# A change to a kernel

A Trainium2 kernel in Tile. Each change is traced through the code before it is run; then its result is given, and at the end why.

## The inputs

From the reference program:

~~~python
kernel_name = 'mk_xattn_seq_d4_seqx_r4_0c78a6'
~~~

The reference program's inputs, by name, type and shape:

~~~text
x: float32 [8, 256, 512]
ctx_2048: float32 [8, 256, 512]
mask_BxS2_bf1: bool [8, 256]
mask_Bx1xSxS2_ff0: float32 [8, 1, 256, 256]
L0_xattn_ln1_w: float32 [512]
L0_xattn_ln1_b: float32 [512]
L0_xattn_q_w: float32 [512, 512]
L0_xattn_q_b: float32 [512]
L0_xattn_k_w: float32 [512, 512]
L0_xattn_k_b: float32 [512]
L0_xattn_v_w: float32 [512, 512]
L0_xattn_v_b: float32 [512]
L0_xattn_cproj_w: float32 [512, 512]
L0_xattn_cproj_b: float32 [512]
L0_xattn_ln2_w: float32 [512]
L0_xattn_ln2_b: float32 [512]
L0_xattn_fc_w: float32 [512, 2048]
L0_xattn_fc_b: float32 [2048]
L0_xattn_proj_w: float32 [2048, 512]
L0_xattn_proj_b: float32 [512]
L1_xattn_w_q: float32 [512, 512]
L1_xattn_w_k: float32 [512, 512]
L1_xattn_w_v: float32 [512, 512]
L1_xattn_w_o: float32 [512, 512]
L1_xattn_alpha: float32 []
L2_xattn_Wq: float32 [512, 512]
L2_xattn_bq: float32 [512]
L2_xattn_Wk: float32 [512, 128]
L2_xattn_bk: float32 [128]
L2_xattn_Wv: float32 [512, 128]
L2_xattn_bv: float32 [128]
L2_xattn_Wo: float32 [512, 512]
L2_xattn_bo: float32 [512]
L2_xattn_gamma: float32 [512]
L2_xattn_beta: float32 [512]
L3_xattn_Wq: float32 [512, 512]
L3_xattn_Wk: float32 [512, 512]
L3_xattn_Wv: float32 [512, 512]
L3_xattn_Wo: float32 [512, 512]
L3_xattn_ln_gamma: float32 [512]
L3_xattn_ln_beta: float32 [512]
L3_xattn_gate: float32 [1]
~~~

## The kernel

This version passes the check below. Parts that the changes do not touch are left out, as marked.

~~~python
from contextlib import ExitStack
import concourse.bass as bass
import concourse.tile as tile
from concourse import mybir
from concourse.masks import make_identity
from concourse._compat import with_exitstack
F = mybir.dt.float32
R = mybir.dt.float32r
U8 = mybir.dt.uint8
AF = mybir.ActivationFunctionType
ALU = mybir.AluOpType
AX = mybir.AxisListType
PSUM = bass.MemoryType.PSUM
STAGE = 4
P = 128
D = 512
PASSES = ((0, 0), (0, 1), (1, 0))
MMUS = 1.0 / 2400.0
B0, B0E = 6.2, 9.0
B2, B3 = 13, 5.0
LEAD = 4
N3, NFA = 0, 4
PRIO = 100
BURST = 4000
EL2 = 18.0
GA, GC = 0.044715, 0.7978845608028654
COLS = [
    ("qb0", 4), ("kb0", 4), ("vb0", 4), ("l1w", 4), ("l1b", 4), ("l2w", 4), ("l2b", 4),
    ("fcb", 16), ("bq2", 4), ("bk2", 1), ("lng", 4), ("lnb", 4),
]
COFF = {}
_o = 0
for _n, _c in COLS:
    COFF[_n] = (_o, _c)
    _o += _c
NCOL = _o
ROWS = ["cproj_b", "proj_b", "bo2", "g2", "b2", "bv2r"]
WORDS = dict(a=2048, b=1024, c=512)
def S(s):
    o = []
    for p in s.split(","):
        k, r = p[0], p[1:].split("-")
        o += [f"{k}{i}" for i in range(int(r[0]), int(r[-1]) + 1)]
    return o
SMALL = dict(sm1=8, st6=4, negm=3, mhl3=3, mhl=2, mx=2, mT=3)
C0_SB = dict(wk="a0-1", wv="a6-7", wq="a8-9", xs="a2-5", x8="a10-11", stg="b0-2", nat="b3-6", vo="b7-8,b11",
             h="b9-10", xt="c0-3", bc="c4-5", m="c6-9")
A0_SB = dict(stack="a12-15", wc="a0-1", w8="a2-5", x8="a10-11", at="a6-7", stg="b3,b4,b6",
             P="b5,b0-2", V="b12,b11", vo="b7", nat="b8,b9", h="b10", hc="c0-3", xt="c4-7", pa="c8-9", bc="c10")
FA_SB = dict(fw="a8-9", pw="a2-3", gs="a4-5", ys="a10-11", stg="b3,b4,b6", hl="c0-3", hr="b7-8", xt="c0-3", x32="c4-7", bc="b9")
FF_SB = dict(fw="a8-9,a12-13", pw="a2-3,a14-15", gs="a4-5,a0-1", ys="a10-11", stg="b3,b4,b12,b1", hl="b10,b5",
             hr="b6,b11,b7,b8", xt="c0-1,c5-7,c9", bc="c10")
L_SB = dict(wq="a12-13", wo="a0-1", ws="a8-9,a2", x8="a4-5,a3", es="a6", cp="a7", at="a10-11", stack="a14-15",
            ks="b0,b1", P="b2,b6,b7", nat="b3,b4", h="b5,b10,b9,b8", am="b11,b12", nd="c0-1,c4", xt="c2", p1="c3",
            bc="c5-7", V="c8,c10,c9")
L3_SB = dict(L_SB, wk="a8-9", wv="a2,a7", x8="a4-5", st5="a3", vo="b3,b4", V="b11,b12",
             xt="c2", x32="c3,c9", pa="c8,c10")
ALLP = list(range(8))
PH_PS = dict(pp=[0, 1, 2], sm=[3, 4], st=[5, 6], av=[7])
@with_exitstack
def tile_xattn_stack(
    ctx: ExitStack,
    tc: tile.TileContext,
    x: bass.AP,
    ctxn: bass.AP,
    ctxT: bass.AP,
# ... lines 67 to 91 left out
):
    nc = tc.nc
    NTOK = x.shape[0]
    NB = NTOK // 256
    NG = NB // 2
    ctx.enter_context(nc.allow_non_contiguous_dma(reason="small strided loads"))
    const = ctx.enter_context(tc.tile_pool(name="const", bufs=1))
    pool = ctx.enter_context(tc.tile_pool(name="slots", bufs=1, reuse_waits="tile"))
    banks = ctx.enter_context(tc.tile_pool(name="banks", bufs=1, space=PSUM, reuse_waits="tile"))
    uid = [0]
    used = {}
    def nm(s):
        uid[0] += 1
        return f"{s}_{uid[0]}"
    class Phase:
        def __init__(self, sb, ps):
            self.sb = {k: S(v) for k, v in sb.items()}
            self.ps = ps
        def _next(self, ring):
            k = tuple(ring)
            used[k] = used.get(k, -1) + 1
            return ring[used[k] % len(ring)]
        def T(self, shape, dt, tag):
            shape = list(shape)
            if tag in SMALL:
                return pool.tile(shape, dt, tag=tag, bufs=SMALL[tag], name=nm(tag))
            s = self._next(self.sb[tag])
            words = WORDS[s[0]]
            t = pool.tile([P, words], dt, tag=s, bufs=1, name=nm(tag))
            n = 1
            for d in shape[1:]:
                n *= d
            assert n <= words, (tag, s, shape)
            t = t[: shape[0], :n]
            if len(shape) > 2:
                names = [f"d{i}" for i in range(1, len(shape))]
                t = t.rearrange(
                    f"p ({' '.join(names)}) -> p {' '.join(names)}", **{k: d for k, d in zip(names[1:], shape[2:])}
                )
            return t
        def T8(self, tag="x8"):
            t = self.T([P, 2, 2, 2, 256], R, tag)
            return [t[:, 0], t[:, 1]]
        def PS(self, tag):
            b = self._next(self.ps[tag])
            return banks.tile([P, D], F, tag=f"bank{b}", bufs=1, name=nm(tag))
    def dram(shape, name):
        return tc.dram_tile(shape, F, name=nm(name))
    def fp(ap):
        return ap.bitcast(F)
    ident = const.tile([P, P], F, name="ident")
    make_identity(nc, ident)
    ones32 = const.tile([P, 32], F, name="ones32")
    nc.gpsimd.memset(ones32, 1.0)
    mhalf = const.tile([P, 4], F, name="mhalf")
    nc.gpsimd.memset(mhalf, -0.5)
    def split(stg, w, scale=None, lo=None):
        lo = lo or nc.gpsimd
        if scale is None:
            nc.scalar.copy(w[:, 0], stg)
            lo.tensor_tensor(w[:, 1], stg, fp(w[:, 0]), ALU.subtract)
        else:
            nc.scalar.activation(w[:, 0], stg, AF.Copy, scale=scale)
            nc.vector.scalar_tensor_tensor(w[:, 1], stg, scale, fp(w[:, 0]), ALU.mult, ALU.subtract)
    def load_w(ph, src, tag, scale=None, lo=None, stag="stg"):
        ws = []
        v = src.rearrange("(i k p) n -> i p k n", k=2, p=P)
        n = src.shape[1]
        for i in range(v.shape[0]):
            stg = ph.T([P, 2, n], F, stag)
            nc.sync.dma_start(out=stg, in_=v[i])
            w = ph.T([P, 2, 2, n], R, tag)
            split(stg, w, scale, lo)
            ws.append(w)
        return ws
    def load_hl(ph, drs, tag):
        ws = []
        for d in drs:
            w = ph.T([P, 2, 2, D], R, tag)
            nc.sync.dma_start(out=fp(w), in_=d)
            ws.append(w)
        return ws
    def sel(ws, j, kc):
        return ws[kc // 2][:, j, kc % 2, :]
    def feat_mm(pt, ws, ft, xs, n=D):
# ... lines 177 to 188 left out
    def tok_mm(pt, xs, tt, ws, n=D):
        k = 0
        for kc in range(4):
            for xj, wj in PASSES:
                nc.tensor.matmul(
                    pt[:, :n],
                    lhsT=sel(xs, xj, kc)[:, tt * P : (tt + 1) * P],
                    rhs=sel(ws, wj, kc),
                    start=(k == 0),
                    stop=(k == 11),
                )
                k += 1
        return 12 * n * MMUS
    def run(gen):
        for _ in gen:
            pass
# ... lines 205 to 208 left out
        live = [True, True]
# ... lines 210 to 218 left out
    class Fillers:
        def __init__(self):
            self.q = []
            self.now = 0.0
            self.acc = 0.0
            self.step = 0
        def add(self, gen, hot=False):
            e = [gen, 0.0]
            if hot:
                self.q.insert(sum(1 for x in self.q if x[2]), e + [True])
            else:
                self.q.append(e + [False])
            return gen
        def tick(self, us, budget):
            self.now += us
            self.acc = min(self.acc + budget, 8.0)
            while self.acc > 0.0 and self.one():
                pass
        def one(self):
            for e in self.q:
                if e[1] <= self.now:
                    self.adv(e)
                    return True
            return False
        def adv(self, e):
            try:
                c = next(e[0])
            except StopIteration:
                self.q.remove(e)
                return
            if c < 0.0:
                e[1] = self.now - c
            else:
                self.now += c
                self.acc -= c
        def until(self, cond):
            n = 0
            while not cond():
                self.adv(self.q[0])
                n += 1
                assert n < 9000
        def drain(self):
            while self.q:
                if not self.one():
                    self.now = min(e[1] for e in self.q)
# ... lines 264 to 277 left out
    def to_feat(ph, tiles, w=None, b=None, tag="x8"):
        n = len(tiles)
        N = n * P
        m = 4 // n
        xs = ph.T8(tag) if n == 2 else [ph.T([P, 2, 2, N], R, tag) for _ in range(2)]
# ... lines 283 to 301 left out
        return xs
    def feat_out(ph, b, xs, wq, qd, biases):
        g, bb = divmod(b, 2)
        for f2 in range(2):
# ... lines 306 to 328 left out
        def free(self):
            free_h.append(self.slot)
    def load_pair(ph, src, tag="h"):
        if ph.sb[tag][0][0] == "b":
            t = ph.T([P, 2, D], F, tag)
            nc.sync.dma_start(out=t, in_=src)
            return [t[:, 0], t[:, 1]]
        ts = []
        for i in range(2):
            t = ph.T([P, D], F, tag)
            nc.sync.dma_start(out=t, in_=src[:, i])
            ts.append(t)
        return ts
    class Lazy:
        def __init__(self, ph):
            self.ph, self.t = ph, None
        def __getitem__(self, i):
            if self.t is None:
                self.t = self.ph.T8("at")
            return self.t[i]
    free_h = []
    def take_pair(ph, src):
        s = free_h.pop(0)
        t = pool.tile([P, WORDS[s[0]]], F, tag=s, bufs=1, name=nm("h"))[:, : 2 * D].rearrange("p (i d) -> p i d", i=2)
        nc.sync.dma_start(out=t, in_=src)
        r = Pair([t[:, 0], t[:, 1]])
        r.slot = s
        return r
    def nat_d(name):
        return [[dram([2, 2, P, 256], name) for _ in range(4)] for _ in range(NG)]
    xp = x.rearrange("(b i p) d -> b p i d", i=2, p=P)
    cp_ = ctxn.rearrange("(b i p) d -> b p i d", i=2, p=P)
    outp = out.rearrange("(b i p) d -> b p i d", i=2, p=P)
    hd = [dram([P, 2, D], "hd") for _ in range(NB)]
    h1d = [dram([P, 2, D], "h1d") for _ in range(NB)]
    h2d = [dram([P, 2, D], "h2d") for _ in range(NB)]
    k0d, q0d, k3d, q3d = (nat_d(n) for n in ("k0d", "q0d", "k3d", "q3d"))
    v0d = [dram([P, 2, D], "v0d") for _ in range(NB)]
    v3d = [dram([P, 2, D], "v3d") for _ in range(NB)]
    q2d = [[dram([2, 96, 4, 256], "q2d") for _ in range(2)] for _ in range(NB)]
    k2d = [dram([96, 4, 2, 256], "k2d") for _ in range(4)]
    avd = [[dram([P, D], "avd") for _ in range(4)] for _ in range(NB)]
    med = [dram([P, 2, 2, D], "med") for _ in range(2)]
    wkvd = dram([P, 2, 2, D], "wkvd")
    mnd = [dram([P, 2, 2, D], "mnd") for _ in range(2)]
    ph1 = Phase(C0_SB, dict(pp=ALLP))
    def load_ctx(ph, g):
        xs = []
        v = ctxT[:, g * D : (g + 1) * D].rearrange("(i k p) n -> i p k n", k=2, p=P)
        for i in range(2):
            stg = ph.T([P, 2, D], F, "stg")
            nc.sync.dma_start(out=stg, in_=v[i])
            t = ph.T([P, 2, 2, D], R, "xs")
            split(stg, t, None, nc.vector)
            xs.append(t)
        return xs
    wk = load_w(ph1, wk0, "wk")
    xs0 = load_ctx(ph1, 0)
    colst = const.tile([P, NCOL], F, name="colst")
    nc.sync.dma_start(out=colst, in_=cols_in)
    scal = const.tile([P, 2], F, name="scal")
# ... lines 390 to 394 left out
    mb0 = ph1.T([NB, 256], R, "m")
    nc.vector.tensor_scalar(mb0, mrow, 1.0, 2.0**100, ALU.subtract, ALU.mult)
    anyv = const.tile([NB, 1], F, name="anyv")
    nc.vector.tensor_reduce(anyv, mrow, AX.X, ALU.max)
    anyv_d = dram([NB, 1], "anyv_d")
    nc.sync.dma_start(out=anyv_d, in_=anyv)
    anyb = const.tile([P, NB], F, name="anyb")
    nc.sync.dma_start(out=anyb, in_=anyv_d.rearrange("b o -> o b").to_broadcast([P, NB]))
    mrow_d = dram([NB, 256], "mrow_d")
    nc.sync.dma_start(out=mrow_d, in_=mrow)
    mb0_d = dram([NB, 256], "mb0_d")
    nc.sync.dma_start(out=mb0_d, in_=fp(mb0))
    def cols(name):
        o, n = COFF[name]
        return colst[:, o : o + n]
    def col(name, i):
        return cols(name)[:, i : i + 1]
    def bcrow(ph, name):
        t = ph.T([P, D], F, "bc")
        i = ROWS.index(name)
        nc.sync.dma_start(out=t, in_=rows_in[i : i + 1, :].to_broadcast([P, D]))
        return t
    SC32 = 1.0 / 32.0**0.5
    qbs = const.tile([P, 4], F, name="qbs")
    nc.vector.tensor_scalar(qbs, cols("qb0"), SC32, None, ALU.mult)
    def values(ph, xs, tts, wv, vd):
        for kt in range(2):
            pt = ph.PS("pp")
            c = tok_mm(pt, xs, tts + kt, wv)
            V = ph.T([P, D], F, "vo")
            nc.scalar.copy(V, pt)
            nc.sync.dma_start(out=vd[:, kt], in_=V)
            yield c
    TR = 8 * 2 * P * MMUS
    class Features:
        def __init__(self, ph, src, w, bias, tag):
            self.__dict__.update(ph=ph, w=w, bias=bias)
            self.hs = load_pair(ph, src, tag)
        def make(self):
            layer_norm_tiles(self.ph, self.hs, 1e-5)
            return to_feat(self.ph, self.hs, self.w, self.bias)
    def kv0(g, xs):
        mbc = ph1.T([P, D], F, "bc")
        nc.sync.dma_start(
            out=mbc, in_=mrow_d.rearrange("b t -> (b t)")[g * D : (g + 1) * D].unsqueeze(0).to_broadcast([P, D])
        )
        for ft in range(4):
            pt = ph1.PS("pp")
            c = feat_mm(pt, wk, ft, xs)
            k32 = ph1.T([P, D], F, "xt")
            nc.vector.scalar_tensor_tensor(k32, pt, col("kb0", ft), mbc, ALU.add, ALU.mult)
            nat = ph1.T([P, 2, 2, 256], R, "nat")
            k3 = k32.rearrange("p (b t) -> p b t", b=2)
            nc.scalar.copy(nat[:, :, 0, :], k3)
            nc.gpsimd.tensor_tensor(nat[:, :, 1, :], k3, fp(nat[:, :, 0, :]), ALU.subtract)
            nc.sync.dma_start(
                out=k0d[g][ft].rearrange("b j p t -> p (b j) t"), in_=fp(nat.rearrange("p b j t -> p (b j) t"))
            )
            yield c
        for bb in range(2):
            yield from values(ph1, xs, 2 * bb, wv, v0d[2 * g + bb])
    wv = load_w(ph1, wv0, "wv")
    run(kv0(0, xs0))
    wq = load_w(ph1, wq0, "wq", scale=SC32)
# ... lines 459 to 466 left out
        def __init__(self, ts):
            self.ts = ts
            self.i = -1
        def next(self):
            self.i += 1
            return self.ts[self.i % len(self.ts)]
    def flat(t):
        return fp(t).rearrange("p h t -> p (h t)")
    class Burst:
        def __enter__(self):
            self.prev = None
            return self
        def __call__(self, o, lhsT, rhs, start, stop):
            def mm():
                self.prev = nc.tensor.matmul(
                    o, lhsT=lhsT, rhs=rhs, start=start, stop=stop, skip_group_check=True
                ).ins
            if self.prev is None:
                mm()
            else:
                with tc.issue_after(self.prev), tc.high_priority(BURST):
                    mm()
        def __exit__(self, *a):
            return False
    class Mha:
        NCH = 4
        US = 0.6
        ELAG = 2.0
        def __init__(self, ph, st, b, ft, qd, kd, vbias):
            self.__dict__.update(ph=ph, st=st, b=b, ft=ft, vbias=vbias)
            g, bb = divmod(b, 2)
            self.qv = qd[g][ft][bb].rearrange("j (d h) t -> (j d) (h t)", h=4)
            self.kv = kd[g][ft][bb].rearrange("j (d h) t -> (j d) (h t)", h=4)
        def load(self):
            b = self.b
            self.qs, self.ks = self.st.next(), self.st.next()
            qf, kf = flat(self.qs), flat(self.ks)
            nc.sync.dma_start(out=kf[0:32], in_=self.kv[0:32])
            nc.sync.dma_start(out=kf[32:96], in_=self.kv)
            nc.sync.dma_start(out=qf[0:64], in_=self.qv)
            nc.sync.dma_start(out=qf[64:96], in_=self.qv[0:32])
            nc.sync.dma_start(
                out=fp(self.ks)[96:97], in_=mb0_d[b : b + 1, :].unsqueeze(1).to_broadcast([1, 4, 256])
            )
        def A(self, h):
            ph, qs, ks = self.ph, self.qs, self.ks
            if h == 0:
                self.negm = ph.T([P, 8], F, "negm")
            pt = ph.PS("sm")
            for qt in range(2):
                nc.tensor.matmul(
                    pt[:, qt * 256 : (qt + 1) * 256],
                    lhsT=qs[0:97, h, qt * P : (qt + 1) * P],
                    rhs=ks[0:97, h, :],
                    start=True,
                    stop=True,
                )
            nc.vector.tensor_reduce(
                self.negm[:, 2 * h : 2 * h + 2], pt.rearrange("p (q k) -> p q k", q=2), AX.X, ALU.max, negate=True
            )
            if h == 3:
                m = self.mhl = ph.T([P, 2, 8], R, "mhl3")
                nc.gpsimd.tensor_copy(m[:, 0], self.negm)
                nc.gpsimd.tensor_tensor(m[:, 1], self.negm, fp(m[:, 0]), ALU.subtract)
        def B(self):
            ph = self.ph
            mp = ph.PS("pp")
            nc.tensor.transpose(mp[0:16, 0:P], fp(self.mhl.rearrange("p j c -> p (j c)")), ident)
            mT = ph.T([32, P], R, "mT")[0:16]
            nc.scalar.copy(mT, mp[0:16, 0:P])
            nc.sync.dma_start(out=flat(self.qs)[97:99], in_=fp(mT))
        def C(self, h):
            ph, qs, ks = self.ph, self.qs, self.ks
            if h == 0:
                self.av = ph.PS("av")
            if h % 2 == 0:
                self.prev = self.p if h else None
                self.p = ph.T([P, 2, 2, 256], F, "P")
            pt = ph.PS("st")
            for kt in range(2):
                nc.tensor.matmul(
                    pt[:, kt * 256 : (kt + 1) * 256],
                    lhsT=ks[0:99, h, kt * P : (kt + 1) * P],
                    rhs=qs[0:99, h, :],
                    start=True,
                    stop=True,
                )
            nc.scalar.activation(self.p[:, h % 2].rearrange("p k t -> p (k t)"), pt, AF.Exp)
            if h == 2:
                self.AV(0, self.prev)
        def AV(self, hp, p):
            ph, av = self.ph, self.av
            pa = ph.T([P, 2, 256], F, "pa")
            nc.gpsimd.tensor_tensor(pa, p[:, :, 0, :], p[:, :, 1, :], ALU.add)
            with Burst() as mm:
                for hh in range(2):
                    h = 2 * hp + hh
                    mm(av[32 * h : 32 * h + 32, 256:512], ones32, pa[:, hh, :], True, False)
                for kt in range(2):
                    for hh in range(2):
                        h = 2 * hp + hh
                        mm(
                            av[32 * h : 32 * h + 32, 0:256],
                            self.V[:, kt, (self.ft * 4 + h) * 32 : (self.ft * 4 + h + 1) * 32],
                            p[:, hh, kt, :],
                            False,
                            kt == 1,
                        )
        def D(self):
            self.AV(1, self.p)
            ph, av, ft = self.ph, self.av, self.ft
            rc = ph.T([P, 2, 256], F, "xt")
            r, o = rc[:, 0], rc[:, 1]
            if self.ph is ph2 and tanh_table[0]:
                nc.vector.reciprocal(r, av[:, 256:512])
            else:
                nc.scalar.activation(r, av[:, 256:512], AF.Ln)
                nc.scalar.activation(r, r, AF.Exp, scale=-1.0)
            nc.vector.tensor_tensor(o, av[:, 0:256], r, ALU.mult)
            hi, lo = self.at[ft // 2][:, 0, ft % 2, :], self.at[ft // 2][:, 1, ft % 2, :]
            if self.vbias is None:
                nc.scalar.copy(hi, o)
                nc.gpsimd.tensor_tensor(lo, o, fp(hi), ALU.subtract)
            else:
                bias = col(self.vbias, ft)
                nc.scalar.activation(hi, o, AF.Identity, bias=bias)
                nc.vector.scalar_tensor_tensor(lo, o, bias, fp(hi), ALU.add, ALU.subtract)
        def E(self):
            pass
    def pipeline(units, before, after, budget):
        n, lag = len(units), 2
        late = []
        for t in range(n + lag + 1):
# ... lines 600 to 603 left out
            if t + 1 < n:
                before(t + 1)
                units[t + 1].load()
            u = units[t] if t < n else None
            w = units[t - 1] if 0 <= t - 1 < n else None
            v = units[t - lag] if 0 <= t - lag < n else None
            nch = max(z.NCH for z in (u, v) if z) if (u or v) else 4
            for i in range(nch):
                us = 0.0
                for z, f in ((u, "A"), (v, "C")):
                    if z and i % (nch // z.NCH) == 0:
                        with tc.high_priority(PRIO):
                            getattr(z, f)(i // (nch // z.NCH))
# ... lines 617 to 627 left out
        for _, e in late:
# ... lines 629 to 631 left out
    ph2 = Phase(A0_SB, PH_PS)
    tg = const.tile([P, 1], F, name="tg")
    nc.scalar.activation(tg, scal[:, 1:2], AF.Tanh)
    tc.keep_in_program_order(nc.scalar.preload_act_table_set("natural_log_exp_and_others"))
    def stacks(ph, tag, n):
        o = []
        for _ in range(n):
            t = ph.T([P, 2, 4, 256], R, tag)
            o += [t[:, 0], t[:, 1]]
        return o
# ... lines 642 to 644 left out
    def proj(ph, b, at, wo, tiles, out_tile):
        for tt in range(2):
            pt = ph.PS("pp")
            c = tok_mm(pt, at, tt, wo)
            out_tile(b, tt, pt, tiles[tt])
            yield c
    def a0_in(b):
        ts = load_pair(ph2, xp[b])
        for t in ts:
            nc.gpsimd.tensor_tensor(t, t, cb, ALU.add)
        return ts
    def a0_out(b, tt, pt, t):
        nc.vector.tensor_tensor(t, pt, t, ALU.add)
        nc.sync.dma_start(out=hd[b][:, tt], in_=t)
        done0[0] += tt
    def fold(ph, wa, wb, dr):
        for jc in range(4):
            pt = ph.PS("pp")
            c = feat_mm(pt, wa, jc, wb)
            nat = ph.T([P, 2, D], R, "nat")
            nc.scalar.copy(nat[:, 0], pt)
            nc.vector.tensor_tensor(nat[:, 1], pt, fp(nat[:, 0]), ALU.subtract)
            nc.sync.dma_start(out=dr[jc // 2][:, :, jc % 2, :], in_=fp(nat))
            yield c
    done0, kv0n, tanh_table = [0], [False], [False]
    q0n = [2]
    l3w = {}
    def l0_x(b):
        return Features(ph2, xp[b], "l1w", "l1b", "hc")
    def l3_x(b):
        return Features(ph2, cp_[b], "lng", "lnb", "hc")
    def a0_fill():
# ... lines 677 to 702 left out
        tc.keep_in_program_order(nc.scalar.preload_act_table_set("exp_and_others"))
        tanh_table[0] = True
        yield from ff.start()
        yield from ff.steps(NFA)
    def fold_all():
        for i, src in enumerate((w2k, w2v)):
            for k, t in enumerate(load_w(ph2, src, "w8")):
                nc.sync.dma_start(out=wkvd[:, i, k], in_=fp(t.rearrange("p j k n -> p (j k n)")))
        wa, wb = load_w(ph2, w1k, "w8"), load_w(ph2, w1q, "w8")
        yield 0.0
        yield from fold(ph2, wa, wb, med)
        wa, wb = load_w(ph2, w1v, "w8"), load_w(ph2, w1oT, "w8")
        yield from fold(ph2, wa, wb, mnd)
    units0 = [Mha(ph2, Ring(st0), b, ft, q0d, k0d, "vb0") for b in range(NB) for ft in range(4)]
    for u in units0:
        u.st = units0[0].st
    wcs, res = {}, {}
    def a0_before(t):
        b = t // 4
        fill.until(lambda: q0n[0] >= min((t + 3) // 4 + 1, NB))
        if t == 2:
            fill.until(lambda: kv0n[0])
        if t == 4:
            wcs["w"] = load_w(ph2, wc0, "wc")
        if t % 4 == 0:
            fill.until(lambda: done0[0] >= b - 1)
            V = ph2.T([P, 2, D], F, "V")
            nc.sync.dma_start(out=V, in_=v0d[b])
            at = Lazy(ph2)
            for ft in range(4):
                units0[t + ft].__dict__.update(V=V, at=at)
    def a0_after(t):
        if t % 4 == 1:
            res[t // 4] = a0_in(t // 4)
        if t % 4 == 3:
            fill.add(proj(ph2, t // 4, units0[t].at, wcs["w"], res[t // 4], a0_out), hot=True)
    ph3 = Phase(FF_SB, dict(pp=ALLP))
    class FeedForward:
        def __init__(self):
            self.ph = Phase(FA_SB, PH_PS)
            self.n = 0
            self.fc = 0
            self.w = {}
        def load_h(self, g, tag):
            return load_pair(self.ph, hd[2 * g], tag) + load_pair(self.ph, hd[2 * g + 1], tag)
        def feats(self, hs):
            return to_feat(self.ph, layer_norm_tiles(self.ph, hs, 1e-5), "l2w", "l2b", tag="ys")
        def load(self, n):
            if n < 4 * NG:
                j = n % 4
                self.w[n] = (
                    load_w(self.ph, wfc[:, j * D : (j + 1) * D], "fw", lo=nc.gpsimd),
                    load_w(self.ph, wpr[j * D : (j + 1) * D, :], "pw", lo=nc.vector),
                )
        def start(self):
            self.pb = bcrow(self.ph, "proj_b")
            self.load(0)
            self.ys = self.feats(self.load_h(0, "hl"))
            yield 4 * TR
        def steps(self, m):
            for _ in range(m):
# ... lines 764 to 799 left out
                for tt in range(4):
# ... lines 801 to 806 left out
                    if more and tt == 1:
                        self.ys = to_feat(self.ph, nxt, "l2w", "l2b", tag="ys")
                    if tt == 3:
                        self.n = n + 1
                    yield c
    ff = FeedForward()
    cb = bcrow(ph2, "cproj_b")
    fill.add(a0_fill())
    pipeline(units0, a0_before, a0_after, lambda t: B0 if 2 <= t < len(units0) else B0E)
    fill.drain()
    ff.ph = ph3
    run(ff.steps((4 * NG if STAGE == 1 else 4 * NG - 1) - ff.n))
    if STAGE == 1:
        return
    ph3.ps = PH_PS
    free_h += S(L_SB["h"])
    ph5, ph6 = Phase(L_SB, PH_PS), Phase(L3_SB, PH_PS)
    bq25 = const.tile([P, 4], F, name="bq25")
    nc.gpsimd.tensor_scalar(bq25, cols("bq2"), 0.25, None, ALU.mult)
    w2od = dram([D, D], "w2od")
    for x_ in range(2):
        nc.sync.dma_start(
            out=w2od.rearrange("(c r x) n -> x c r n", r=16, x=2)[x_],
            in_=w2o.rearrange("(c x r) n -> x c r n", x=2, r=16)[x_],
        )
    zero = ph5.T([96, 2048], F, "ws")
    nc.gpsimd.memset(zero, 0.0)
    for t in k2d:
        nc.sync.dma_start(out=t.rearrange("r f u t -> r (f u t)"), in_=zero)
    class Context:
        def __init__(self, b):
            self.b = b
        def load(self):
            b = self.b
            self.we = load_hl(ph5, med, "ws")
            self.xs = ph5.T8()
            stg = ph5.T([P, 2, 2, 256], F, "nat")
            nc.sync.dma_start(
                out=stg.rearrange("p i k n -> p (i k) n"),
                in_=ctxT[:, b * 256 : (b + 1) * 256].rearrange("(i p) n -> p i n", p=P),
            )
            for i in range(2):
                split(stg[:, i], self.xs[i])
            (w,) = load_hl(ph5, [wkvd], "ws")
            w = w.rearrange("p i s (j k n) -> p (i s) j k n", j=2, k=2)
            self.wk = [w[:, 0], w[:, 1]]
            self.wv = [w[:, 2], w[:, 3]]
        def scores_side(self):
            es = ph5.T([P, 2, 2, 2, 256], R, "es")
            self.es = [es[:, 0], es[:, 1]]
            for i in range(2):
                pt = ph5.PS("pp")
                for k in range(2):
                    c = feat_mm(pt[:, k * 256 : (k + 1) * 256], self.we, 2 * i + k, self.xs, n=256)
                p3 = pt.rearrange("p (k t) -> p k t", k=2)
                nc.scalar.copy(self.es[i][:, 0], p3)
                nc.vector.tensor_tensor(self.es[i][:, 1], p3, fp(self.es[i][:, 0]), ALU.subtract)
                yield 2 * c
            self.wn = load_hl(ph5, mnd, "ws")
        def kv(self):
            b, xs = self.b, self.xs
            pt = ph5.PS("pp")
            c = feat_mm(pt, self.wk, 0, xs, n=256)
            nat = ph5.T([P, 2, 2, 256], R, "nat")
            hi, lo = nat[:, 0, 0, :], nat[:, 0, 1, :]
            nc.scalar.activation(hi, pt[:, 0:256], AF.Identity, bias=col("bk2", 0))
            nc.vector.scalar_tensor_tensor(lo, pt[:, 0:256], col("bk2", 0), fp(hi), ALU.add, ALU.subtract)
            for s, j in enumerate((0, 0, 1)):
                for u in range(2):
                    r = 32 * s + 16 * u
                    nc.sync.dma_start(
                        out=k2d[b % 4][r : r + 16, :, u, :].rearrange("d f t -> (d f) t"),
                        in_=fp(nat[64 * u : 64 * u + 64, 0, j]),
                    )
            yield c
            pt = ph5.PS("pp")
            for kt in range(2):
                c = tok_mm(pt[:, kt * P : (kt + 1) * P], xs, kt, self.wv, n=P)
            self.vo = ph5.T([P, 2, 8, 32], F, "V")
            nc.gpsimd.memset(self.vo[:, :, :, 16:32], 1.0)
            for kt in range(2):
                nc.vector.tensor_tensor(
                    self.vo[:, kt, :, 0:16],
                    pt[:, kt * P : (kt + 1) * P].rearrange("p (v d) -> p v d", d=16),
                    bvr.rearrange("p (v d) -> p v d", d=16),
                    ALU.add,
                )
            yield 2 * c
        def rows(self, kt):
            if kt == 0:
                self.cp = ph5.T([P, 2, 2, D], R, "cp")
            pt = ph5.PS("pp")
            c = tok_mm(pt, self.xs, kt, self.wn)
            nc.scalar.copy(self.cp[:, 0, kt, :], pt)
            nc.vector.tensor_tensor(self.cp[:, 1, kt, :], pt, fp(self.cp[:, 0, kt, :]), ALU.subtract)
            yield c
    class L1:
        def __init__(self, b):
            self.b = b
        def load(self):
            self.hs = hts[self.b] = take_pair(ph5, h1d[self.b])
        def features(self):
            self.xs = to_feat(ph5, self.hs)
# ... lines 910 to 973 left out
    POOL_ADDS = ((0, 1), (1, 1), (2, 1))
    class Gqa:
        NCH = 4
        US = 0.8
        ELAG = EL2
        def __init__(self, st, kst, b, ft):
            self.__dict__.update(ph=ph5, st=st, kst=kst, b=b, ft=ft)
        def load(self):
            self.qs, self.ks = self.st.next(), self.kst.next()
            b, (f2, i) = self.b, divmod(self.ft, 2)
            nc.sync.dma_start(out=flat(self.qs)[0:96], in_=q2d[b][f2][i].rearrange("r h t -> r (h t)"))
            nc.sync.dma_start(out=fp(self.ks)[0:96], in_=k2d[b % 4][:, self.ft])
# ... lines 986 to 1018 left out
        def B(self):
            ph = self.ph
            mp = ph.PS("pp")
            nc.tensor.transpose(mp[0:32, 0:P], fp(self.mhl.rearrange("p u j c -> p (u j c)")), ident)
            mT = ph.T([32, P], R, "mT")
            nc.scalar.copy(mT, mp[0:32, 0:P])
            nc.sync.dma_start(out=flat(self.qs)[96:100], in_=fp(mT))
        def C(self, i):
            ph = self.ph
            hp, u = divmod(i, 2)
            if i == 0:
                self.av = ph.PS("av")
                self.ps = []
            p = ph.T([P, 2, 2, 256], F, "P")
            for kt in range(2):
                pt = ph.PS("st")
                nc.tensor.matmul(
                    pt,
                    lhsT=self.ks[0:100, u, kt * P : (kt + 1) * P],
                    rhs=self.qs[0:100, 2 * hp : 2 * hp + 2, :].rearrange("p h t -> p (h t)"),
                    start=True,
                    stop=True,
                )
                am = self.amT[:, kt, :].unsqueeze(1).to_broadcast([P, 2, 256])
                p3 = pt.rearrange("p (h t) -> p h t", h=2)
                if (i, kt) in POOL_ADDS:
                    nc.scalar.copy(p[:, kt], p3)
                    last["pool"] = nc.gpsimd.tensor_tensor(p[:, kt], p[:, kt], am, ALU.add).ins
                else:
                    nc.vector.tensor_tensor(p[:, kt], p3, am, ALU.add)
            pf = p.rearrange("p k h t -> p (k h t)")
            last["act"] = nc.scalar.activation(pf, pf, AF.Exp).ins
            self.ps.append(p)
            if i == 2:
                self.AV(0)
        def AV(self, hp):
            with Burst() as mm:
                for kt in range(2):
                    for u in (1, 0):
                        g = 2 * u + hp
                        mm(
                            self.av[32 * g : 32 * g + 32, :],
                            self.vo[:, kt, 2 * self.ft + u, :],
                            self.ps[2 * hp + u][:, kt].rearrange("p h t -> p (h t)"),
                            kt == 0,
                            kt == 1,
                        )
        def D(self):
            self.AV(1)
            ph = self.ph
            b, ft = self.b, self.ft
            avs = ph.T([P, D], F, "xt")
            nc.scalar.copy(avs, self.av)
            nc.sync.dma_start(out=avd[b][ft], in_=avs)
            self.nd = ph.T([P, 2, 256], F, "nd")
            dv = avd[b][ft].rearrange("(g n r) (x t) -> n g r x t", g=4, n=2, x=2)
            for n in range(2):
                nc.sync.dma_start(out=self.nd[:, n, :], in_=dv[n])
        def E(self):
            with tc.issue_after(last["act"]), tc.issue_after(last["pool"]):
                self.E_()
        def E_(self):
            nd, ft = self.nd, self.ft
            nc.scalar.activation(nd[:, 1, :], nd[:, 1, :], AF.Ln)
            nc.scalar.activation(nd[:, 1, :], nd[:, 1, :], AF.Exp, scale=-1.0)
            nc.gpsimd.tensor_tensor(nd[:, 0, :], nd[:, 0, :], nd[:, 1, :], ALU.mult)
            hi, lo = self.at[ft // 2][:, 0, ft % 2, :], self.at[ft // 2][:, 1, ft % 2, :]
            nc.gpsimd.tensor_copy(hi, nd[:, 0, :])
            nc.gpsimd.tensor_tensor(lo, nd[:, 0, :], fp(hi), ALU.subtract)
# ... lines 1088 to 1098 left out
        for kt in range(2):
# ... lines 1100 to 1137 left out
    def l3_fill():
        free_h.append("a6")
        w = dict(
            q=load_w(ph6, w3qT, "wq", scale=SC32, stag="nat"),
            k=load_w(ph6, w3kT, "wk", stag="nat"),
            v=load_w(ph6, w3vT, "wv", stag="nat"),
        )
        nq, nk = 0, N3
        def multiply(job):
            kind, b, xs = job
            if kind == "q":
                yield from feat_out(ph6, b, xs, w["q"], q3d, None)
                ready[0] += 1
            else:
                yield from feat_out(ph6, b, xs, w["k"], k3d, None)
                yield from values(ph6, xs, 0, w["v"], v3d[b])
                k3n[0] += 1
        made = loaded = None
        while True:
            job = None
            if nq < NB and nq in posted and (nq <= nk or nk == NB):
                job = ("q", nq, take_pair(ph6, h2d[nq]))
                nq += 1
            elif nk < NB and nk <= nq + 3:
                job = ("k", nk, take_pair(ph6, cp_[nk]))
                nk += 1
            if not (job or made or loaded):
                if nq == nk == NB:
                    return
                yield -1.0
                continue
            nxt = None
            if loaded:
                kind, b, hs = loaded
                if kind == "k":
                    layer_norm_tiles(ph6, hs, 1e-5)
                nxt = (kind, b, to_feat(ph6, hs, *(("lng", "lnb") if kind == "k" else ())))
                hs.free()
                yield 2 * TR
            if made:
                yield from multiply(made)
            made, loaded = nxt, job
# ... lines 1180 to 1186 left out
        ys = layer_norm_tiles(ph5, hb, 1e-6)
# ... lines 1188 to 1195 left out
    gco = const.tile([P, NB], F, name="gco")
# ... lines 1197 to 1199 left out
    def a3_out(b, tt, pt, t):
        nc.vector.scalar_tensor_tensor(t, pt, gco[:, b : b + 1], t, ALU.mult, ALU.add)
        nc.sync.dma_start(out=outp[b][:, tt], in_=t)
        if tt:
            res[b].free()
    n2 = 4 * NB
    bvr = const.tile([P, P], F, name="bvr")
    nc.sync.dma_start(out=bvr, in_=rows_in[5:6, 0:P].to_broadcast([P, P]))
    fill.add(mix(ff.steps(1), l12_fill()))
    fill.until(lambda: ff.n == 4 * NG)
    tc.keep_in_program_order(nc.scalar.preload_act_table_set("natural_log_exp_and_others"))
    st = stacks(ph5, "stack", 2)
    kst = [ph5.T([P, 4, 256], R, "ks") for _ in range(2)]
    one = const.tile([4, 256], F, name="one")
    nc.gpsimd.memset(one, 1.0)
    for t in kst:
        nc.gpsimd.memset(fp(t), 0.0)
        for i in range(4):
            u = i % 2
            nc.sync.dma_start(out=fp(t)[96 + 2 * u : 98 + 2 * u, i, :], in_=one[0:2])
    for t in st:
        nc.gpsimd.memset(fp(t[96:P]), 0.0)
    ring2 = Ring(st)
    ringk = Ring([t[:, 2 * i : 2 * i + 2] for t in kst for i in range(2)])
    ring3 = Ring([])
    units = [Gqa(ring2, ringk, b, ft) for b in range(NB) for ft in range(4)]
    units += [Mha(ph6, ring3, b, ft, q3d, k3d, None) for b in range(NB) for ft in range(4)]
    def before2(t):
        if t % 4:
            return
        b = t // 4
        fill.until(lambda: ready[0] > b)
        if b == NB - 1:
            fill.add(l3_fill())
        if b == 0:
            wts["o2"] = load_w(ph5, w2od, "wo", stag="nat")
        m = ph5.T([P, 2, 2, 256], F, "am")
        am, amT = m[:, 0], m[:, 1]
        nc.sync.dma_start(out=am, in_=amask[b].rearrange("(q p) k -> p q k", p=P))
        nc.sync.dma_start(out=amT, in_=amaskT[b].rearrange("(q p) k -> p q k", p=P))
        at = Lazy(ph5)
        for ft in range(4):
            units[t + ft].__dict__.update(am=am, amT=amT, vo=vos[b], at=at)
    def before3(t):
        b, ft = divmod(t - n2, 4)
        if b == 0:
            if ft == 0:
                ring3.ts = stacks(ph6, "st5", 1) + [st[0], st[1], kst[0], st[2], st[3], kst[1]]
            for t_ in ring3.ts[2 * ft : 2 * ft + 2]:
                nc.gpsimd.memset(fp(t_[96:P]), 1.0)
        if ft == 0:
            fill.until(lambda: ready[0] > NB + b and k3n[0] > b)
            V = ph6.T([P, 2, D], F, "V")
            nc.sync.dma_start(out=V, in_=v3d[b])
            at = Lazy(ph5)
            for i in range(4):
                units[t + i].__dict__.update(V=V, at=at)
    def after(t):
        b = (t % n2) // 4
        if t >= n2 and t % 4 == 1:
            res[b] = take_pair(ph6, h2d[b])
        if t % 4 == 3:
            if t < n2:
                fill.add(l2_post(b, units[t].at), hot=True)
            else:
                fill.until(lambda: "o3" in wts)
                fill.add(proj(ph5, b, units[t].at, wts["o3"], res[b], a3_out), hot=True)
    pipeline(
        units,
        lambda t: before2(t) if t < n2 else before3(t),
        after,
        lambda t: B2 if t < n2 else B3,
    )
    fill.drain()
_OUTS = [((8, 256, 512), "float32")]
# ... lines 1275 to 1277 left out
    def c(a):
        return np.ascontiguousarray(a)
    def headw(w):
        return c(w.reshape(512, 4, 4, 32).transpose(0, 1, 3, 2).reshape(512, 512))
    def vcol(v, n):
        return v.reshape(n, 128).T
    def headv(v):
        return v.reshape(4, 4, 32).transpose(0, 2, 1).reshape(4, 128).T
# ... lines 1286 to 1307 left out
    am = g["mask_Bx1xSxS2_ff0"].reshape(nb, 256, 256)
# ... lines 1309 to 1339 left out
def kernel(**inputs):
# ... lines 1341 to 1348 left out
    for name, a in _layout(inputs).items():
        arrays[f"in_{name}_dram"] = a
        args.append(
            nc.dram_tensor(f"in_{name}_dram", a.shape, _mybir.dt.from_np(a.dtype), kind="ExternalInput").ap()
        )
    ntok = shape[0] * shape[1]
    args.append(nc.dram_tensor("out_0_dram", (ntok, shape[2]), _mybir.dt.float32, kind="ExternalOutput").ap())
# ... lines 1356 to 1360 left out
~~~

## The check

Each version is built for the chip and then run in the instruction-level simulator with its race detector on. The run must end, and the outputs must be finite and agree with the reference within bounds. A version can fail by a data race, a semaphore race, a deadlock, NaN or inf, wrong values, a read of memory that it has not written, or a refusal by the build. The simulator fills memory that was never written with NaN and refuses most reads of bytes that still belong to an earlier tile. Tile gives a tile its slot at its first write; tiles of one tag take their slots in the order in which the code first writes them, while other ready work may be reordered; a deadlock over slots is found when the kernel is built. The race detector takes semaphore waits and drains, with what follows from them, as order. Queue order serves between TensorE's matmuls and transposes, except in the row-tile case below; on another engine it does not order a compute instruction's write after an earlier compute instruction's read, whatever the distance. It also counts as data races, when nothing orders them, two engines on one PSUM bank and 32-partition quadrant, reads included; two matmuls from different row tiles of one tiling mode into one bank and quadrant; and two Pool instructions in which different Q7 cores both read or both write the same 16 partitions, the cores being counted from each operand's start partition. A wait on an engine's compute instruction covers its earlier compute instructions. Most reads of SBUF or PSUM bytes last written under another tensor's name are refused, padding included.

## Change 1, to the kernel above

~~~diff
--- before.py
+++ after.py
@@ -35,7 +35,7 @@
     _o += _c
 NCOL = _o
 ROWS = ["cproj_b", "proj_b", "bo2", "g2", "b2", "bv2r"]
-WORDS = dict(a=2048, b=1024, c=512)
+WORDS = dict(a=2048, b=1024, c=512, v=1536)
 def S(s):
     o = []
     for p in s.split(","):
@@ -43,18 +43,18 @@
         o += [f"{k}{i}" for i in range(int(r[0]), int(r[-1]) + 1)]
     return o
 SMALL = dict(sm1=8, st6=4, negm=3, mhl3=3, mhl=2, mx=2, mT=3)
-C0_SB = dict(wk="a0-1", wv="a6-7", wq="a8-9", xs="a2-5", x8="a10-11", stg="b0-2", nat="b3-6", vo="b7-8,b11",
-             h="b9-10", xt="c0-3", bc="c4-5", m="c6-9")
+C0_SB = dict(wk="a0-1", wv="a6-7", wq="a8-9", xs="a2-5", x8="a10-11", stg="b0-2", nat="b3-6", vo="b7-8,v0",
+             h="b9-10", xt="c0-3", bc="c4-5", m="c6-8")
 A0_SB = dict(stack="a12-15", wc="a0-1", w8="a2-5", x8="a10-11", at="a6-7", stg="b3,b4,b6",
-             P="b5,b0-2", V="b12,b11", vo="b7", nat="b8,b9", h="b10", hc="c0-3", xt="c4-7", pa="c8-9", bc="c10")
+             P="b5,b0-2", V="v1,v0", vo="b7", nat="b8,b9", h="b10", hc="c0-3", xt="c4-7", bc="c8")
 FA_SB = dict(fw="a8-9", pw="a2-3", gs="a4-5", ys="a10-11", stg="b3,b4,b6", hl="c0-3", hr="b7-8", xt="c0-3", x32="c4-7", bc="b9")
-FF_SB = dict(fw="a8-9,a12-13", pw="a2-3,a14-15", gs="a4-5,a0-1", ys="a10-11", stg="b3,b4,b12,b1", hl="b10,b5",
-             hr="b6,b11,b7,b8", xt="c0-1,c5-7,c9", bc="c10")
+FF_SB = dict(fw="a8-9,a12-13", pw="a2-3,a14-15", gs="a4-5,a0-1", ys="a10-11", stg="b3,b4,v1,b1", hl="b10,b5",
+             hr="b6,v0,b7,b8", xt="c0-1,c4-7", bc="c8")
 L_SB = dict(wq="a12-13", wo="a0-1", ws="a8-9,a2", x8="a4-5,a3", es="a6", cp="a7", at="a10-11", stack="a14-15",
-            ks="b0,b1", P="b2,b6,b7", nat="b3,b4", h="b5,b10,b9,b8", am="b11,b12", nd="c0-1,c4", xt="c2", p1="c3",
-            bc="c5-7", V="c8,c10,c9")
-L3_SB = dict(L_SB, wk="a8-9", wv="a2,a7", x8="a4-5", st5="a3", vo="b3,b4", V="b11,b12",
-             xt="c2", x32="c3,c9", pa="c8,c10")
+            ks="b0,b1", P="b2,b6,b7", nat="b3,b4", h="b5,b10,b9,b8", nd="c0-1,c4", xt="c2", p1="c3",
+            bc="c5-7", V="c8", va="v0", vb="v1")
+L3_SB = dict(L_SB, wk="a8-9", wv="a2,a7", x8="a4-5", st5="a3", vo="b3,b4", V="v0-1",
+             xt="c2", x32="c3,c8")
 ALLP = list(range(8))
 PH_PS = dict(pp=[0, 1, 2], sm=[3, 4], st=[5, 6], av=[7])
 @with_exitstack
@@ -141,8 +141,6 @@
         return ap.bitcast(F)
     ident = const.tile([P, P], F, name="ident")
     make_identity(nc, ident)
-    ones32 = const.tile([P, 32], F, name="ones32")
-    nc.gpsimd.memset(ones32, 1.0)
     mhalf = const.tile([P, 4], F, name="mhalf")
     nc.gpsimd.memset(mhalf, -0.5)
     def split(stg, w, scale=None, lo=None):
@@ -363,8 +361,8 @@
     h1d = [dram([P, 2, D], "h1d") for _ in range(NB)]
     h2d = [dram([P, 2, D], "h2d") for _ in range(NB)]
     k0d, q0d, k3d, q3d = (nat_d(n) for n in ("k0d", "q0d", "k3d", "q3d"))
-    v0d = [dram([P, 2, D], "v0d") for _ in range(NB)]
-    v3d = [dram([P, 2, D], "v3d") for _ in range(NB)]
+    v0d = [dram([P, 2, 768], "v0d") for _ in range(NB)]
+    v3d = [dram([P, 2, 768], "v3d") for _ in range(NB)]
     q2d = [[dram([2, 96, 4, 256], "q2d") for _ in range(2)] for _ in range(NB)]
     k2d = [dram([96, 4, 2, 256], "k2d") for _ in range(4)]
     avd = [[dram([P, D], "avd") for _ in range(4)] for _ in range(NB)]
@@ -421,9 +419,10 @@
         for kt in range(2):
             pt = ph.PS("pp")
             c = tok_mm(pt, xs, tts + kt, wv)
-            V = ph.T([P, D], F, "vo")
-            nc.scalar.copy(V, pt)
-            nc.sync.dma_start(out=vd[:, kt], in_=V)
+            V = ph.T([P, 8, 3, 32], F, "vo")
+            nc.gpsimd.memset(V[:, :, 1, :], 1.0)
+            nc.scalar.copy(V[:, :, 0:3:2, :], pt.rearrange("p (v x d) -> p v x d", x=2, d=32))
+            nc.sync.dma_start(out=vd[:, kt], in_=V.rearrange("p v x d -> p (v x d)"))
             yield c
     TR = 8 * 2 * P * MMUS
     class Features:
@@ -535,12 +534,13 @@
             mT = ph.T([32, P], R, "mT")[0:16]
             nc.scalar.copy(mT, mp[0:16, 0:P])
             nc.sync.dma_start(out=flat(self.qs)[97:99], in_=fp(mT))
-        def C(self, h):
+        def C(self, i):
             ph, qs, ks = self.ph, self.qs, self.ks
-            if h == 0:
+            h = (0, 2, 1, 3)[i]
+            if i == 0:
                 self.av = ph.PS("av")
-            if h % 2 == 0:
-                self.prev = self.p if h else None
+            if i % 2 == 0:
+                self.prev = self.p if i else None
                 self.p = ph.T([P, 2, 2, 256], F, "P")
             pt = ph.PS("st")
             for kt in range(2):
@@ -551,25 +551,19 @@
                     start=True,
                     stop=True,
                 )
-            nc.scalar.activation(self.p[:, h % 2].rearrange("p k t -> p (k t)"), pt, AF.Exp)
-            if h == 2:
+            nc.scalar.activation(self.p[:, i % 2].rearrange("p k t -> p (k t)"), pt, AF.Exp)
+            if i == 2:
                 self.AV(0, self.prev)
-        def AV(self, hp, p):
-            ph, av = self.ph, self.av
-            pa = ph.T([P, 2, 256], F, "pa")
-            nc.gpsimd.tensor_tensor(pa, p[:, :, 0, :], p[:, :, 1, :], ALU.add)
+        def AV(self, x, p):
+            v = 192 * self.ft + 32 * x
             with Burst() as mm:
-                for hh in range(2):
-                    h = 2 * hp + hh
-                    mm(av[32 * h : 32 * h + 32, 256:512], ones32, pa[:, hh, :], True, False)
                 for kt in range(2):
-                    for hh in range(2):
-                        h = 2 * hp + hh
+                    for hh in (1, 0):
                         mm(
-                            av[32 * h : 32 * h + 32, 0:256],
-                            self.V[:, kt, (self.ft * 4 + h) * 32 : (self.ft * 4 + h + 1) * 32],
+                            self.av[64 * hh : 64 * hh + 64, 256 * x : 256 * x + 256],
+                            self.V[:, kt, v + 96 * hh : v + 96 * hh + 64],
                             p[:, hh, kt, :],
-                            False,
+                            kt == 0,
                             kt == 1,
                         )
         def D(self):
@@ -577,12 +571,22 @@
             ph, av, ft = self.ph, self.av, self.ft
             rc = ph.T([P, 2, 256], F, "xt")
             r, o = rc[:, 0], rc[:, 1]
-            if self.ph is ph2 and tanh_table[0]:
-                nc.vector.reciprocal(r, av[:, 256:512])
+            tanh = self.ph is ph2 and tanh_table[0]
+            for h in range(4):
+                x = h % 2
+                s = 32 * (h ^ 1)
+                nc.scalar.activation(
+                    r[32 * h : 32 * h + 32],
+                    av[s : s + 32, 256 * x : 256 * x + 256],
+                    AF.Copy if tanh else AF.Ln,
+                )
+            if tanh:
+                nc.vector.reciprocal(r, r)
             else:
-                nc.scalar.activation(r, av[:, 256:512], AF.Ln)
                 nc.scalar.activation(r, r, AF.Exp, scale=-1.0)
-            nc.vector.tensor_tensor(o, av[:, 0:256], r, ALU.mult)
+            for h in range(4):
+                x, g = h % 2, slice(32 * h, 32 * h + 32)
+                nc.vector.tensor_tensor(o[g], av[g, 256 * x : 256 * x + 256], r[g], ALU.mult)
             hi, lo = self.at[ft // 2][:, 0, ft % 2, :], self.at[ft // 2][:, 1, ft % 2, :]
             if self.vbias is None:
                 nc.scalar.copy(hi, o)
@@ -726,7 +730,7 @@
             wcs["w"] = load_w(ph2, wc0, "wc")
         if t % 4 == 0:
             fill.until(lambda: done0[0] >= b - 1)
-            V = ph2.T([P, 2, D], F, "V")
+            V = ph2.T([P, 2, 768], F, "V")
             nc.sync.dma_start(out=V, in_=v0d[b])
             at = Lazy(ph2)
             for ft in range(4):
@@ -833,6 +837,11 @@
     nc.gpsimd.memset(zero, 0.0)
     for t in k2d:
         nc.sync.dma_start(out=t.rearrange("r f u t -> r (f u t)"), in_=zero)
+    keep = {}
+    def kept(tag):
+        if tag not in keep:
+            keep[tag] = ph5.T([P, D if tag == "V" else 1536], F, tag)
+        return keep[tag]
     class Context:
         def __init__(self, b):
             self.b = b
@@ -882,7 +891,8 @@
             pt = ph5.PS("pp")
             for kt in range(2):
                 c = tok_mm(pt[:, kt * P : (kt + 1) * P], xs, kt, self.wv, n=P)
-            self.vo = ph5.T([P, 2, 8, 32], F, "V")
+            vo = kept("vb")[:, 1024:] if b % 3 == 1 else kept("va")[:, 1024:] if b % 3 == 2 else kept("V")
+            self.vo = vo.rearrange("p (k v d) -> p k v d", k=2, v=8)
             nc.gpsimd.memset(self.vo[:, :, :, 16:32], 1.0)
             for kt in range(2):
                 nc.vector.tensor_tensor(
@@ -1233,7 +1243,7 @@
             fill.add(l3_fill())
         if b == 0:
             wts["o2"] = load_w(ph5, w2od, "wo", stag="nat")
-        m = ph5.T([P, 2, 2, 256], F, "am")
+        m = kept(("va", "vb")[b % 2])[:, 0:1024].rearrange("p (i k n) -> p i k n", i=2, k=2)
         am, amT = m[:, 0], m[:, 1]
         nc.sync.dma_start(out=am, in_=amask[b].rearrange("(q p) k -> p q k", p=P))
         nc.sync.dma_start(out=amT, in_=amaskT[b].rearrange("(q p) k -> p q k", p=P))
@@ -1249,7 +1259,7 @@
                 nc.gpsimd.memset(fp(t_[96:P]), 1.0)
         if ft == 0:
             fill.until(lambda: ready[0] > NB + b and k3n[0] > b)
-            V = ph6.T([P, 2, D], F, "V")
+            V = ph6.T([P, 2, 768], F, "V")
             nc.sync.dma_start(out=V, in_=v3d[b])
             at = Lazy(ph5)
             for i in range(4):
~~~

### Trace

1. The hunks in order.
   - `WORDS` gains `v=1536` words.
   - The slot maps drop `b11-12`, `c9-10` and the `pa` and `am` tags. They add `v0-1`, `va`, `vb`; `x32` of `L3_SB` becomes `c3,c8`.
   - `ones32` goes.
   - `v0d`/`v3d` grow to 768 columns.
   - `values` writes a `[P, 8, 3, 32]` tile with ones in the middle.
   - `C` takes heads in the order 0, 2, 1, 3.
   - `AV` makes 64-row matmuls; `pa` and the ones matmuls go.
   - `D` gathers sums from shifted quadrants.
   - `V` becomes `[P, 2, 768]` in both phases.
   - `kept` holds `va`, `vb`, `V` for the Gqa part; `self.vo` and the mask tile become views of them.

2. Space. Before, a 16 × 8 KiB + b 13 × 4 + c 11 × 2 = 128 + 52 + 22 = 202 KiB. After, a 128 + b0-10 44 + c0-8 18 + v 2 × 6 = 202 KiB, less 128 bytes for `ones32`. The slot total does not grow.

3. Slot shapes. `S("v1,v0")` gives `v1`, `v0`, and `WORDS[s[0]]` is 1536. `V` needs 2 × 768 = 1536, which fits exactly. `vo` needs 8 × 3 × 32 = 768, which fits `b` and `v`. `stg` and `hr` need 1024 and fit `v1`, `v0`; `load_pair` tests `ph.sb[tag][0][0]`, which is still `b` for `b6`. The `m` ring shrinks to three slots; its earlier users are in left-out lines.

4. `values`. The memset fills `V[:, :, 1, :]`; the ScalarE copy fills indices 0 and 2. Together they write all 768 columns under this name before the DMA reads them. GpSimd touches SBUF only. Each pair v holds [even head, ones, odd head], and DRAM rows are fully written.

5. `AV` indices. For ft=0, x=0, hh=0 the stationary columns are 0:64, giving head 0 and ones. For x=0, hh=1 they are 96:160, head 2 and ones. For x=1, hh=0 they are 32:96, ones and head 1. For ft=3, x=1, hh=1 they run from 576+32+96=704 to 768, ones and head 3 of that block, which ends at the edge. `p[:, hh]` holds heads (0, 2) for x=0 and (1, 3) for x=1, matching `h = (0, 2, 1, 3)[i]`; `prev` at i=2 is the first pair.

6. PSUM placement. Head 0's values land on rows 0-31 and its sums on 32-63, columns 0:256. Head 1's sums land on rows 0-31 and its values on 32-63, columns 256:512. `D` reads sums at `32 * (h ^ 1)` and values at `32 * h`, columns `256 * x`; both agree.

7. Does a `start` clear a live sum? The Trainium skill (PSUM) says it clears bits over the bank × quadrants written. hh=1 covers quadrants 2-3 and hh=0 covers 0-1. x=1 opens only in `D`, after x=0 is complete in TensorE order, and cleared bits leave data alone. Both groups use 128 rows, so no row tiles differ. Closed.

8. `D` on the engines. ScalarE reads 32 rows of PSUM at one quadrant and writes SBUF at another; each operand carries its own start. The four writes cover r before `Exp` or `reciprocal`. VectorE has one PSUM input, with in0, in1 and output on the same quadrant. Tile orders the ScalarE and VectorE accesses to the bank, as both are on one tile.

9. `kept` masks. b=0 takes `va[:, 0:1024]`, b=1 `vb`, b=2 `va` again. The write for b=2 is coded in `before2(8)`, at t=7, while unit 3's `C` is coded at t=5, so the program-order WAR edge is right. The last, b=7, goes to `vb`, whose b=5 readers ended at t=25.

10. `kept` values. Contexts 0, 3, 6 share `V` in `c8`; 1, 4, 7 share `vb`; 2, 5 share `va`. Context(3) must be coded after unit 3's reads, since one tile now means program order instead of a slot wait. The lead of `l12_fill` is left out. Under the old three-slot ring, a kv far ahead would have held a `pp` bank against a later `B`, which suggests, without proving, that the lead is short enough.

11. Mha `V` on `v0` is coded at t=31, after unit 27's `C` at t=29, the last user of `va` with b=6 masks. `v1` is coded at t=35, after unit 31's at t=33. Both waits point backward.

12. `x32` on `c8`. Could it wait on code written later? `l3_fill` is added by `before2(28)`, called at t=27. `V` of b=6 sits in `c8` until unit 27's `AV`, coded from t=29. An `x32` tile coded at t=27 or 28 therefore waits for a later reader. If its source held a `pp` bank that `B` of unit 27 (t=28) needs, a cycle would close. The ring starts at `c3`, three `pp` banks rotate, and ready work may pass the blocked write. Where `x32` is used and how much filler is coded before that `B` lie in left-out `feat_out`, `to_feat` and `pipeline`. The danger is open, not shown.

13. FF overlap. `kept("vb")` may be written beside the last FF step, which used `v1` for `stg`. `load(n)` does nothing for n = 4·NG, so no new staging should follow if, as seems likely, step n loads n + 1; the `steps` lines are left out.

14. Weighing. Layout, flags, shapes and space all close. The riskiest new accesses are the shared `c8` for `x32`, a possible slot deadlock, and the program-order reuse of `vo`, possible wrong values. Neither is established by printed lines. The forecast is a pass, with a deadlock as the main alternative.

Verdict before the run: it passes the check (chance of passing: 56 in 100).

### Result

The version deadlocked.

~~~text
DeadlockException: Deadlock detected!
Tile x32_2574_12841 (needed by I-12842, InstTensorScalarPtr from kernel.py::297) is waiting for a slot of tag 'c8' of pool 'slots' (bufs=1); all of that tag's slots are held by V_1509_7464.
Tile h_2705_13574 (needed by I-13575, InstDMACopy from kernel.py::351) is waiting for a slot of tag 'a6' of pool 'slots' (bufs=1); all of that tag's slots are held by h_2586_12933.
Tile pp_2584_12928 (needed by I-12929, InstMatmult from kernel.py::1032) is waiting for a slot of tag 'bank0' of pool 'banks' (bufs=1); all of that tag's slots are held by pp_2573_12836.
Tile h_2731_13712 (needed by I-13713, InstDMACopy from kernel.py::351) is waiting for a slot of tag 'b5' of pool 'slots' (bufs=1); all of that tag's slots are held by h_2637_13215.
Tile pp_2643_13230 (needed by I-13231, InstMatmult from kernel.py::285) is waiting for a slot of tag 'bank1' of pool 'banks' (bufs=1); all of that tag's slots are held by pp_2621_13138.
Tile pp_2645_13240 (needed by I-13241, InstMatmult from kernel.py::285) is waiting for a slot of tag 'bank2' of pool 'banks' (bufs=1); all of that tag's slots are held by pp_2628_13172.
Tile mhl_2690_13510 (needed by I-13511, InstTensorScalarPtr from kernel.py::1025) is waiting for a slot of tag 'mhl' of pool 'slots' (bufs=2); all of that tag's slots are held by mhl_2535_12718, mhl_2651_13288.
Tile h_2784_13994 (needed by I-13995, InstDMACopy from kernel.py::351) is waiting for a slot of tag 'b10' of pool 'slots' (bufs=1); all of that tag's slots are held by h_2666_13365.
Tile h_2886_14493 (needed by I-14494, InstDMACopy from kernel.py::351) is waiting for a slot of tag 'b9' of pool 'slots' (bufs=1); all of that tag's slots are held by h_2165_10937.
If the tiles on a line above must be live at the same time, raise bufs= for their tag or give some of them another tag.
  line 1366, in kernel: with _tile.TileContext(nc, schedule_with_timeline_sim=True) as tc:
~~~

## Trying a fix

Step 12 found it: `x32_2574` waits for `c8`, held by `V_1509`, the kept tile of contexts 0, 3 and 6. Its likely source `pp_2573` keeps `bank0` from `pp_2584`, likely the `mp` of a Gqa `B` ahead of V's last readers. `x32` needs a slot with short-lived holders.

~~~diff
--- before.py
+++ after.py
@@ -55,5 +55,5 @@
             bc="c5-7", V="c8", va="v0", vb="v1")
 L3_SB = dict(L_SB, wk="a8-9", wv="a2,a7", x8="a4-5", st5="a3", vo="b3,b4", V="v0-1",
-             xt="c2", x32="c3,c8")
+             xt="c2", x32="c3,c2")
 ALLP = list(range(8))
 PH_PS = dict(pp=[0, 1, 2], sm=[3, 4], st=[5, 6], av=[7])
~~~

`c2` holds only `xt` tiles; in both printed `D` methods their readers are coded at once, so waits of `x32` there should point backward. Two slots remain, no space is added, and `c8` stays with the kept values. An unprinted longer use of `xt`, or the reuse of `vo` across contexts, hidden so far by the deadlock, could still fail; both look less likely than a pass. Chance of passing: 77 in 100.

The patched version passed the check.

The run confirms that, with `x32` off `c8`, the build ends and the check passes; the patched version was not run on a chip. It does not test the bank edge by itself: the message gives the wait of `pp_2584` on `bank0`, held by `pp_2573`, but that `x32_2574` is computed from `pp_2573` is inferred, since the lines that write `x32` are left out. The patch cures the fault and keeps the whole change. It gives up the separation of `x32` from `xt` on `c2`. The forecast's "holds only `xt` tiles" is true of the last phases; earlier, `hl="c0-3"` and `hc="c0-3"` use `c2` too.

## Why change 1 failed

The rule comes from the check's statement and the message: a tile's first write waits until the slot's earlier tile is released, and a deadlock arises when that release needs work held up behind the wait. Before the change `x32` rotated over `c3,c9` and the values over `c8,c10,c9`. The last values in `c9` were those of b = 5. The last `C` that reads them, unit 23's, is coded at t = 25, before `l3_fill` is added at t = 27; the call of its `D`, which also reads them, is in left-out lines.

On a chip. The build stops while the instructions are being ordered, so no program exists and nothing reaches a chip.

The trace in hindsight. Step 12 found the right place, "`V` of b=6 sits in `c8` until unit 27's `AV`", and even the bank that would likely close the cycle, but ended "open, not shown". Step 14 then forecast a pass. Step 12 set against the danger that ready work may pass the blocked write and that three `pp` banks rotate. Neither helped: the rotation had given `pp_2584` the tag `bank0`, so it could take no other bank, and it was not ready while `pp_2573` held that one. The printed maps argued otherwise: before the change `c9`, the slot that `x32` shared with the values, took only every third context, each as a tile of its own. The change made `c8` one tile held from b = 0 through b = 6, and put that slot in `x32`'s ring.

Step 10 noticed the single shared tile, yet weighed it for values only, not for how long it holds the slot. Its remark about a kv far ahead is an inference: how far ahead `kv` is coded is in left-out lines. The possible wrong values that step 14 named lie in lines the patched version keeps; that version passed.

To carry over. When a change turns a rotating tag into one long-lived tile, list every other tag on that slot. For each, ask whether its first write can be coded before the tile's last reader, and whether its wait then holds up anything that the reader's chain needs, such as a PSUM bank or another slot.
